# A change to a kernel

A Trainium2 kernel in raw Bass. Each change is traced through the code before it is run; then its result is given, and at the end why.

## The kernel

This version passes the check below. Parts that the changes do not touch are left out, as marked.

~~~python
from contextlib import ExitStack
import concourse.bass as bass
from concourse import mybir
ALU = mybir.AluOpType
ACT = mybir.ActivationFunctionType
AX = mybir.AxisListType
F32 = mybir.dt.float32
BF16 = mybir.dt.bfloat16
I32 = mybir.dt.int32
U8 = mybir.dt.uint8
P = 128
EPS = 1e-5
SLOPE = 0.2
BIG = 1.0e30
SKIP = 1.0e6
G = 7
class Tally:
    def __init__(self, eng, sem):
        self.eng, self.sem, self.n = eng, sem, 0
    def of(self, ins):
        ins.then_inc(self.sem, 1)
        self.n += 1
        return ins
    def wait(self, n=None):
        self.eng.wait_ge(self.sem, self.n if n is None else n)
    def step(self, ins):
        self.of(ins)
        self.wait()
def graph_layers(nc, x, src, dst, ea, typ, w_node, b_node, w_edge, b_edge, w_msg, b_msg, w_rel, att_q,
                 att_k, bias, out):
    N, D = x.shape
    E = src.shape[0]
    R = w_rel.shape[1]
    TL = -(-E // P)
    NG = TL // G
    EP = P * TL
    QF, LAST = E // P, E % P
    GD = G * D
    HALVES = ((0, 512), (512, GD))
    SL = TL
    FULL, REST = E // SL, E % SL
    assert D == P and TL % G == 0 and NG % 2 == 0 and QF == TL - 1 and 0 < LAST < P
    assert FULL == P - 1 and 0 < REST < SL
    BR = 10
    BC = N // P // BR
    BREM = N - BC * BR * P
    assert BREM <= P and (N // P) % BR == 0
    SLOTS = 3
    K_A = 3
    K_H = [K_A + NG, K_A + NG + 2 + 10]
    K_M = [K_H[0] + 2, K_H[1] + 3]
    K_E = [K_M[0] + 10, BC + 1]
    HA = (7, 5)
    N0 = [(h + 1) * (R - 1) + 2 for h in HA]
    PIECES = 7
    N1 = [n + 2 * (PIECES - 1) + 8 for n in N0]
    N_S = [{N1[j] + s * (NG * (R - 1) - 1 - N1[j]) // HA[j]: s for s in range(HA[j])} for j in range(2)]
    CARRIES = ("turn", "turn", "max", None, "sum", "whole")
    W = 2 * BR + 2 * G
    XD, XS = 2 * BR, 2 * BR + G
    assert K_E[0] == K_H[1] and 0 < K_E[1] - K_M[1] < NG
    x1_table = nc.dram_tensor("x1_table", (EP, D), F32).ap()
    h1_table = nc.dram_tensor("h1_table", (EP, D), F32).ap()
    typ_rows = nc.dram_tensor("typ_rows", (TL, P), U8).ap()
    same_rows = nc.dram_tensor("same_rows", (TL, P), U8).ap()
    alpha_rows = nc.dram_tensor("alpha_rows", (TL, P), F32).ap()
    with ExitStack() as ctx:
        def sb(name, shape, dt=F32):
            return ctx.enter_context(nc.sbuf_tensor(name, shape, dt))
        def sem(name):
            return ctx.enter_context(nc.semaphore(name))
        xs = sb("xs", [P, TL, D])
        ys = sb("ys", [P, TL, D])
        xd = sb("xd", [P, TL, D])
        work = sb("work", [P, 2, GD])
        stage = sb("stage", [P, SLOTS * BR * D])
        opT = sb("opT", [P, 2, GD])
        typB = sb("typB", [P, 2, GD], U8)
        sameB = sb("sameB", [P, 2, GD], U8)
        wr = sb("wr", [P, R, D])
        q8c = sb("q8c", [P, TL, R])
        q8r = sb("q8r", [TL, R, P])
        mixed = sb("mixed", [P, 2, P])
        identS = sb("identS", [P, P + 2])
        carryF = sb("carryF", [TL, TL])
        carryB = sb("carryB", [TL, TL])
        relu_row = sb("relu_row", [P, 2, P])
        turn = sb("turn", [P, P + 1])
        far = sb("far", [1, TL])
        kpad = sb("kpad", [P, 2 * TL - 1])
        wqk = sb("wqk", [P, 2, R])
        qk = sb("qk", [P, 2, 2])
        k1col = sb("k1col", [P, 1])
        bcol = sb("bcol", [P, 8])
        first = sb("first", [P, 1])
        tail = sb("tail", [P, 1])
        skip = sb("skip", [P, 2])
        keep = sb("keep", [TL, 2])
        epsc = sb("epsc", [P, 1])
        srcI = sb("srcI", [P, TL], I32)
        dstG = sb("dstG", [P, TL], I32)
        outI = sb("outI", [P, TL], I32)
        posI = sb("posI", [P, TL], I32)
        src1 = sb("src1", [P, TL])
        rcpC = sb("rcpC", [P, TL])
        same, nxt, pre, suf, gate, rcp, qR, t0, keyed = (sb("r_" + n, [TL, P]) for n in
                                                          ("same", "next", "pre", "suf", "gate", "rcp", "q", "t0", "keyed"))
        lg_a, fm_a, mx_a = (sb("r_" + n, [P, P]) for n in ("lg", "fm", "m"))
        colbf = sb("colbf", [P, 2, SL + 1], BF16)
        st = sb("st", [P, 2, W, 6])
        sm = sb("sm", [P, 2, W, 2])
        df = sb("df", [P, 2, W])
        rs = sb("rs", [P, 2, W])
        nm = sb("nm", [P, 2, W])
        ps_y = ctx.enter_context(nc.psum_tensor("ps_y", [P, 2, 1024], F32))
        ps_t = ctx.enter_context(nc.psum_tensor("ps_t", [P, 1024], F32))
        ps_k = ctx.enter_context(nc.psum_tensor("ps_k", [P, 512], F32))
        ps_s = ctx.enter_context(nc.psum_tensor("ps_s", [P, 512], F32))
        ident = identS[:, 1:P + 1]
        sd = df
        m_node, m_edge = mixed[:, 0, :], mixed[:, 1, :]
        hot = mixed[0:TL].rearrange("p a b -> p (a b)").bitcast(U8).rearrange("p (r e) -> p r e", e=P)
        lg, fm, mx = (a[0:TL, :] for a in (lg_a, fm_a, mx_a))
        lgC, fmC, mxC = (a[:, 0:TL] for a in (lg_a, fm_a, mx_a))
        S0 = 6 * G
        def scr(n, width=1):
            return xd[:, S0 + n:S0 + n + width, :].rearrange("p a b -> p (a b)")
        srcR, typR, dstR, prevR, nextR = (scr(n)[0:TL, :].bitcast(I32) for n in range(5))
        dstS, aboveS, diffS, lowS = (scr(5 + n)[:, 0:SL].bitcast(I32) for n in range(4))
        srcF, dstF, outF = (scr(9 + n)[0:TL, :] for n in range(3))
        w_sm = scr(12, 3).rearrange("p (a b) -> p a b", a=3)
        w_mT = scr(15)
        diags = scr(16, 2)[0:TL, 0:2 * TL]
        spread = scr(18, 2)[0:TL, :]
        typ8, same8 = (scr(21 + n)[0:TL, 0:P // 4].bitcast(U8) for n in range(2))
        ones = scr(55)
        wT = xd[:, S0 + 23:S0 + 23 + 2 * R, :]
        w_all = xd[:, S0 + 23 + 2 * R:S0 + 23 + 4 * R, :]
        srcB = work[:, 0, :].bitcast(I32)
        stepT = work[:, 1, 0:GD // 2].bitcast(BF16)
        hits = work[:, 1, GD // 2:GD // 2 + G * SL // 2].bitcast(BF16).rearrange("p (t c) -> p t c", c=SL)
        def slot(c):
            b = c % SLOTS
            return stage[:, b * BR * D:(b + 1) * BR * D].rearrange("p (r d) -> p r d", d=D)
        def grp(t, g):
            return t[:, g * G:g * G + G, :]
        def cols_of(t, g):
            return grp(t, g).rearrange("p a b -> p (a b)")
        def grpc(t, g):
            return t[:, g * G:g * G + G]
        def home(n):
            g = n // (R - 1)
            return n % 2 if g == 0 else n % 3 if n % 3 < 2 else 1 + g
        def masked(n):
            return work[:, home(n), :] if home(n) < 2 else cols_of(xs, home(n) - 2)
        def earlier_use(n):
            return max((m for m in range(n) if home(m) == home(n)), default=None)
        def back(t):
            return ps_s[:, t * P:(t + 1) * P] if t < 4 else ps_k[:, (t - 4) * P:(t - 3) * P]
        def wide(ap, n):
            return ap.unsqueeze(2).to_broadcast([ap.shape[0], ap.shape[1], n])
        def mid(ap, n):
            return ap.unsqueeze(1).to_broadcast([ap.shape[0], n, ap.shape[1]])
        src_in = sem("src_in"); idx_in = sem("idx_in"); par_in = sem("par_in"); w0_in = sem("w0_in"); w1_in = sem("w1_in")
        ea_in = [sem(f"ea_in{c}") for c in range(NG // 2)]
        flags_out = sem("flags_out"); srcB_in = sem("srcB_in")
        typB_in = [sem(f"typB_in{u}") for u in range(2)]
        sameB_in = [sem(f"sameB_in{u}") for u in range(2)]
        bulk_in = [sem(f"bulk_in{b}") for b in range(SLOTS)]
        bulk_out = [sem(f"bulk_out{b}") for b in range(SLOTS)]
        xs_in = [[sem(f"xs_in{j}{u}") for u in range(2)] for j in range(3)]
        xd_in = [sem(f"xd_in{u}") for u in range(2)]
        tab_out = [[sem(f"tab_out{j}{u}") for u in range(2)] for j in range(2)]
        rows_out = sem("rows_out")
        skips = sem("skips"); consts = sem("consts"); fills = sem("fills")
        src_f = sem("src_f"); src_T = sem("src_T"); src_r = sem("src_r"); flags_f = sem("flags_f")
        dst_f = sem("dst_f"); dst_T = sem("dst_T"); dst_r = sem("dst_r")
        diag_r = sem("diag_r"); diag_p = sem("diag_p"); deg_r = sem("deg_r"); deg_T = sem("deg_T")
        wmT_p = sem("wmT_p"); wmT_s = sem("wmT_s"); wrT_p = sem("wrT_p"); wrT_s = sem("wrT_s")
        bsum_r = sem("bsum_r"); mix_p = sem("mix_p"); mix_s = sem("mix_s"); c_r = sem("c_r")
        wqk_p = sem("wqk_p"); wqk_s = sem("wqk_s"); prol_d = sem("prol_d"); k_r = sem("k_r")
        pro = sem("dve_steps")
        b_sum = sem("b_sum"); b_sd = sem("b_sd"); b_rs = sem("b_rs"); b_norm1 = sem("b_norm1"); b_norm2 = sem("b_norm2")
        p_step = sem("p_step"); p_row = sem("p_row"); p_ready = sem("p_ready")
        a_T = sem("a_T"); a_Ts = sem("a_Ts"); a_msg = sem("a_msg"); a_ys = sem("a_ys"); a_scan = sem("a_scan")
        a_norm = sem("a_norm")
        x_T = sem("x_T"); x_used = sem("x_used")
        f_sum = sem("f_sum"); f_sd = sem("f_sd"); f_rs = sem("f_rs")
        f_rows = [sem(f"f_rows{j}") for j in range(3)]
        f_q = [sem(f"f_q{j}") for j in range(2)]; f_qs = [sem(f"f_qs{j}") for j in range(2)]
        q_T = sem("q_T"); q_used = sem("q_used")
        cy_in = sem("cy_in"); cy_ps = sem("cy_ps")
        w_diff = sem("w_diff")
        m_T = [sem(f"m_T{j}") for j in range(2)]; m_Ts = [sem(f"m_Ts{j}") for j in range(2)]
        m_mask = [sem(f"m_mask{j}") for j in range(2)]; m_used = [sem(f"m_used{j}") for j in range(2)]
        m_ys = [sem(f"m_ys{j}") for j in range(2)]; m_k = [sem(f"m_k{j}") for j in range(2)]
        s_arg = [sem(f"s_arg{j}") for j in range(2)]; s_exp = [sem(f"s_exp{j}") for j in range(2)]
        s_alpha = [sem(f"s_alpha{j}") for j in range(2)]
        k_read = [sem(f"k_read{j}") for j in range(2)]
        al_out = sem("al_out"); al_in = [sem(f"al_in{i}") for i in range(NG - min(HA))]
        g_mul = [sem(f"g_mul{j}") for j in range(2)]
        g_scan = [sem(f"g_scan{j}") for j in range(2)]; g_act = [sem(f"g_act{j}") for j in range(2)]
        g_T = [sem(f"g_T{j}") for j in range(2)]; last_used = sem("last_used")
        refill = sem("refill")
        x_bulk = x[0:BC * BR * P].rearrange("(p r) d -> p r d", p=P)
        o_bulk = out[0:BC * BR * P].rearrange("(p r) d -> p r d", p=P)
        x1_rows = x1_table.rearrange("(t p) d -> p t d", p=P)
        h1_rows = h1_table.rearrange("(t p) d -> p t d", p=P)
        src_pad = src.unsqueeze(0)
        typ_flat = typ_rows.rearrange("t p -> (t p)").unsqueeze(0)
        same_flat = same_rows.rearrange("t p -> (t p)").unsqueeze(0)
        alpha_flat = alpha_rows.rearrange("t p -> (t p)").unsqueeze(0)
        def part(j, s):
            return int(s >= HA[j])
        def alpha_at(j, s):
            i = s - HA[j] * part(j, s)
            earlier = [(jj, ss) for jj in range(2) for ss in range(NG)
                       if ss - HA[jj] * part(jj, ss) == i and (jj, ss) <= (j, s)]
            return al_in[i], 16 * len(earlier)
        Q16 = QF // 16 * 16
        BLOCKS = ((0, Q16), (Q16, QF))
        WHOLE = ((0, 112), (112, FULL))
        N_IDX = 4 + 3 + 3 + 3 + 3 + 2
        N_PAR = 15
        block = ctx.enter_context(nc.Block())
        @block.sync
        def _(sp):
            def load_rows(dest, v, s):
                for lo, hi in BLOCKS:
                    sp.dma_start(dest[lo:hi, :], v[lo * P:hi * P].rearrange("(t p) -> t p", p=P)).then_inc(s, 16)
                sp.dma_start(dest[QF:TL, 0:LAST], v[QF * P:E].unsqueeze(0)).then_inc(s, 16)
            def src_spread(g):
                if (g + 1) * GD <= E:
                    sp.dma_start(srcB, src_pad[:, g * GD:(g + 1) * GD].to_broadcast([P, GD])).then_inc(srcB_in, 16)
                    return
                real = E - g * GD
                sp.dma_start(srcB[:, 0:real], src_pad[:, g * GD:E].to_broadcast([P, real])).then_inc(srcB_in, 16)
                sp.dma_start(srcB[:, real:GD], src_pad[:, 0:GD - real].to_broadcast([P, GD - real])).then_inc(srcB_in, 16)
            def same_spread(n):
                g = n % NG
                sp.dma_start(sameB[:, n % 2, :], same_flat[:, g * GD:(g + 1) * GD].to_broadcast([P, GD])).then_inc(sameB_in[n % 2], 16)
            def typ_spread(n):
                g = n % NG
                sp.dma_start(typB[:, n % 2, :], typ_flat[:, g * GD:(g + 1) * GD].to_broadcast([P, GD])).then_inc(typB_in[n % 2], 16)
            def edges(c):
                t0_, t1_ = 2 * c * G, min(2 * (c + 1) * G, QF)
                sp.dma_start(ys[:, t0_:t1_, :], ea[t0_ * P:t1_ * P].rearrange("(t p) d -> p t d", p=P)).then_inc(ea_in[c], 16)
                if t1_ == QF:
                    sp.dma_start(ys[0:LAST, QF, :], ea[QF * P:E]).then_inc(ea_in[c], 16)
                    sp.dma_start(ys[LAST:P, QF, :], ea[0:P - LAST]).then_inc(ea_in[c], 16)
            def bulk_step(k):
                b = (k - 1) % SLOTS
                sp.wait_ge(b_norm2, k)
                sp.dma_start(o_bulk[:, (k - 1) * BR:k * BR, :], slot(b)).then_inc(bulk_out[b], 16)
                if k + SLOTS - 1 > BC:
                    return
                sp.wait_ge(bulk_out[b], 16 * ((k - 1) // SLOTS + 1))
                if k + SLOTS - 1 == BC:
                    sp.dma_start(slot(b)[0:BREM, 0, :], x[BC * BR * P:N]).then_inc(bulk_in[b], 16)
                    return
                c = k + SLOTS - 1
                sp.dma_start(slot(b), x_bulk[:, c * BR:(c + 1) * BR, :]).then_inc(bulk_in[b], 16)
            load_rows(srcR, src, src_in)
            sp.dma_start(srcR[QF:TL, LAST:P], src[0:P - LAST].unsqueeze(0)).then_inc(src_in, 16)
            src_spread(0)
            sp.wait_ge(fills, 5)
            load_rows(dstR, dst, idx_in)
            sp.dma_start(prevR[0:1, 1:P], dst[0:P - 1].unsqueeze(0)).then_inc(idx_in, 16)
            sp.dma_start(prevR[1:QF, :], dst[P - 1:QF * P - 1].rearrange("(t p) -> t p", p=P)).then_inc(idx_in, 16)
            sp.dma_start(prevR[QF:TL, 0:LAST], dst[QF * P - 1:E - 1].unsqueeze(0)).then_inc(idx_in, 16)
            for lo, hi in BLOCKS:
                sp.dma_start(nextR[lo:hi, :], dst[lo * P + 1:hi * P + 1].rearrange("(t p) -> t p", p=P)).then_inc(idx_in, 16)
            sp.dma_start(nextR[QF:TL, 0:LAST - 1], dst[QF * P + 1:E].unsqueeze(0)).then_inc(idx_in, 16)
            for lo, hi in WHOLE:
                sp.dma_start(dstS[lo:hi, :], dst[lo * SL:hi * SL].rearrange("(p t) -> p t", t=SL)).then_inc(idx_in, 16)
            sp.dma_start(dstS[FULL:P, 0:REST], dst[FULL * SL:E].unsqueeze(0)).then_inc(idx_in, 16)
            for lo, hi in WHOLE:
                sp.dma_start(aboveS[lo + 1:hi + 1, :], dst[lo * SL:hi * SL].rearrange("(p t) -> p t", t=SL)).then_inc(idx_in, 16)
            load_rows(typR, typ, idx_in)
# ... lines 280 to 282 left out
                sp.dma_start(slot(c), x_bulk[:, c * BR:(c + 1) * BR, :]).then_inc(bulk_in[c], 16)
            sp.wait_ge(flags_f, 1)
            sp.dma_start(typ_rows, typ8).then_inc(flags_out, 16)
            sp.dma_start(same_rows, same8).then_inc(flags_out, 16)
            sp.wait_ge(p_step, 1)
            src_spread(1)
            sp.wait_ge(flags_out, 32)
            same_spread(0)
            same_spread(1)
            for c in range(2, SLOTS):
                sp.dma_start(slot(c), x_bulk[:, c * BR:(c + 1) * BR, :]).then_inc(bulk_in[c], 16)
            for k in range(1, K_A):
                bulk_step(k)
            edges(1)
            typ_spread(0)
            typ_spread(1)
            sp.dma_start(wr[:], w_rel[0].rearrange("r f g -> f r g")).then_inc(w0_in, 16)
            for g in range(NG + 1):
                if 0 < g < NG - 1:
                    sp.wait_ge(p_step, g + 1)
                    src_spread(g + 1)
                if g % 2 and g // 2 + 2 < NG // 2:
                    edges(g // 2 + 2)
                if g < NG:
                    sp.wait_ge(a_scan, g + 1)
                    same_spread(g + 2)
                if g:
                    sp.wait_ge(f_rows[0], g)
                    sp.dma_start(grp(x1_rows, g - 1), grp(xd, g - 1)).then_inc(tab_out[0][(g - 1) % 2], 16)
                    bulk_step(K_A + g - 1)
            def alpha_spread(j, half):
                lo, hi = (HA[j], NG) if half else (0, HA[j])
                sp.wait_ge(s_alpha[j], half + 1)
                sp.dma_start(alpha_rows[lo * G:hi * G, :] if not half else alpha_rows, lg[lo * G:hi * G, :] if not half else lg).then_inc(al_out, 16)
                sp.wait_ge(al_out, 16 * (2 * j + half + 1))
                sp.wait_ge(m_T[j], hi)
                for g in range(lo, hi):
                    sp.dma_start(cols_of(xs, g), alpha_flat[:, g * GD:(g + 1) * GD].to_broadcast([P, GD])).then_inc(alpha_at(j, g)[0], 16)
            def sums_step(j, g):
                sp.wait_ge(g_scan[j], g + 1)
                n = (1 + j) * NG + g + 2
                if n < 3 * NG:
                    same_spread(n)
            def h1_store(g):
                sp.wait_ge(f_rows[1], g + 1)
                sp.dma_start(grp(h1_rows, g), grp(ys, g)).then_inc(tab_out[1][g % 2], 16)
            for j in range(2):
                for k in range(K_H[j], K_M[j]):
                    bulk_step(k)
                for g in range(NG):
                    if K_M[j] + g < K_E[j]:
                        bulk_step(K_M[j] + g)
                    if j == 1 and K_M[j] + g == K_E[j]:
                        sp.wait_ge(b_norm2, BC + 1)
                        sp.dma_start(out[BC * BR * P:N], slot(BC)[0:BREM, 0, :]).then_inc(bulk_out[BC % SLOTS], 16)
                    for r in range(1, R):
                        n = g * (R - 1) + r - 1
                        if n == N0[j] + 2 * (PIECES - 1):
                            alpha_spread(j, 0)
                        if n in N_S[j]:
                            sums_step(j, N_S[j][n])
                            if j == 0 and N_S[j][n]:
                                h1_store(N_S[j][n] - 1)
                    sp.wait_ge(m_mask[j], (g + 1) * (R - 1))
                    n = j * NG + g + 2
                    if n < 2 * NG:
                        typ_spread(n)
                if j == 0:
                    h1_store(HA[0] - 1)
                    sp.wait_ge(m_used[0], NG * (R - 1))
                    sp.dma_start(wr[:], w_rel[1].rearrange("r f g -> f r g")).then_inc(w1_in, 16)
                alpha_spread(j, 1)
                for g in range(HA[j], NG):
                    sums_step(j, g)
                    if j == 0:
                        h1_store(g)
        @block.gpsimd
        def _(pool):
            nc.gpsimd.memset(dstR, N).then_inc(fills, 1)
            nc.gpsimd.memset(prevR, -1).then_inc(fills, 1)
            nc.gpsimd.memset(nextR, -1).then_inc(fills, 1)
            nc.gpsimd.memset(dstS, N).then_inc(fills, 1)
            nc.gpsimd.memset(aboveS, -1).then_inc(fills, 1)
            nc.gpsimd.memset(ones, 1.0).then_inc(consts, 1)
            nc.gpsimd.memset(epsc[:], EPS).then_inc(consts, 1)
            nc.gpsimd.memset(identS[:], 0.0).then_inc(consts, 1)
            nc.gpsimd.memset(turn[:], 0.0).then_inc(consts, 1)
            nc.gpsimd.memset(kpad[:], 0.0).then_inc(consts, 1)
            for j in range(2):
                nc.gpsimd.memset(skip[:, j:j + 1], 0.0).then_inc(consts, 1)
            pool.wait_ge(consts, 7)
            for j in range(2):
                nc.gpsimd.affine_select(out=skip[:, j:j + 1], in_=skip[:, j:j + 1], compare_op=ALU.is_ge, fill=-BIG,
                                        base=HA[j] * G - 1, pattern=[[0, 1]], channel_multiplier=-1).then_inc(skips, 1)
            nc.gpsimd.affine_select(out=identS[:], in_=identS[:], compare_op=ALU.not_equal, fill=1.0, base=1,
                                    pattern=[[-1, P + 2]], channel_multiplier=1).then_inc(consts, 1)
            def gather(g, buf, table, idx, sems, bound=None):
                u = g % 2
                if g >= 2:
                    pool.wait_ge(sems[u], 16 * G * (g // 2))
                for t in range(g * G, g * G + G):
                    extra = {} if bound is None else dict(bounds_check=bound, oob_is_err=False)
                    nc.gpsimd.indirect_dma_start(
                        out=buf[:, t, :], out_offset=None, in_=table,
                        in_offset=bass.IndirectOffsetOnAxis(ap=idx[:, t:t + 1], axis=0), **extra).then_inc(sems[u], 16)
            pool.wait_ge(src_r, 1)
            for g in range(NG):
                if g == 1:
                    pool.wait_ge(c_r, 1)
                elif g:
                    pool.wait_ge(a_scan, g - 1)
                gather(g, xs, x, srcI, xs_in[0])
                if g == 0:
                    pool.wait_ge(dst_r, 1)
                elif g == 1:
                    pool.wait_ge(a_ys, 1)
                if g * G + G > S0 and (g - 1) * G + G <= S0:
                    pool.wait_ge(prol_d, 1)
                    pool.wait_ge(flags_out, 32)
                    pool.wait_ge(mix_s, 2)
                    pool.wait_ge(wqk_s, 1)
                gather(g, xd, x, dstG, xd_in)
            for j in range(2):
                pool.wait_ge(p_ready, 1)
                if j == 1:
                    for g in range(NG):
                        pool.wait_ge(g_mul[0], g + 1)
                        nc.gpsimd.tensor_copy(grp(xs, g), mid(relu_row[:, 0, :], G)).then_inc(refill, 1)
                for u in range(2):
                    pool.wait_ge(tab_out[j][u], 16 * NG // 2)
                for g in range(NG):
                    pool.wait_ge((a_norm, refill)[j], g + 1)
                    gather(g, xs, (x1_table, h1_table)[j], posI, xs_in[j + 1], EP - 1)
            for b in range(SLOTS):
                pool.wait_ge(bulk_out[b], 16 * len(range(b, BC + 1, SLOTS)))
            for g in range(NG):
                pool.wait_ge(f_rows[2], g + 1)
                for t in range(g * G, g * G + G):
                    nc.gpsimd.indirect_dma_start(
                        out=out, out_offset=bass.IndirectOffsetOnAxis(ap=outI[:, t:t + 1], axis=0),
                        in_=xd[:, t, :], in_offset=None, bounds_check=N - 1, oob_is_err=False).then_inc(rows_out, 16)
            pool.wait_ge(rows_out, 16 * TL)
        @block.tensor
        def _(pe):
            identQ = ident[0:TL, 0:TL]
            pe.wait_ge(consts, 8)
            pe.wait_ge(src_f, 1)
            pe.transpose(ps_s[:, 0:TL], srcF, identQ).then_inc(src_T, 1)
            pe.wait_ge(dst_f, 1)
            pe.transpose(ps_t[:, 512:512 + TL], dstF, identQ)
            pe.transpose(ps_t[:, 512 + P:512 + P + TL], outF, identQ).then_inc(dst_T, 1)
            pe.wait_ge(diag_r, 1)
            pe.matmul(ps_k[0:TL, P:P + 2 * TL], ones[0:TL, 0:TL], diags, start=True, stop=True).then_inc(diag_p, 1)
            pe.wait_ge(par_in, 16 * N_PAR)
            pe.transpose(ps_t[:, 0:P], w_sm[:, 0, :], ident).then_inc(wmT_p, 1)
            for a in range(2 * R):
                mm = pe.transpose(ps_y[:, a // R, a % R * P:(a % R + 1) * P], w_all[:, a, :], ident)
            mm.then_inc(wrT_p, 1)
            pe.wait_ge(wmT_s, 1)
            pe.matmul(ps_t[:, P:2 * P], w_sm[:, 1, :], w_mT, start=True, stop=True)
            pe.matmul(ps_t[:, 2 * P:3 * P], w_sm[:, 2, :], w_mT, start=True, stop=True)
            pe.wait_ge(bsum_r, 1)
            pe.matmul(ps_t[:, 3 * P:3 * P + 1], w_mT, bcol[:, 2:3], start=True, stop=True).then_inc(mix_p, 1)
            uses = [0]
            def carry_product(mat, rhs, n):
                uses[0] += 1
                pe.wait_ge(cy_in, uses[0])
                pe.matmul(ps_s[0:TL, 0:n], mat[:], rhs, start=True, stop=True).then_inc(cy_ps, 1)
            def carry_turn():
                uses[0] += 1
                pe.wait_ge(cy_in, uses[0])
                pe.transpose(ps_s[:, 0:P], turn[:, 0:P], ident).then_inc(cy_ps, 1)
            carry_product(carryF, t0[:, P - 1:P], 1)
            pe.wait_ge(deg_r, 1)
            pe.transpose(ps_s[:, 3 * P:3 * P + TL], rcp[:], identQ).then_inc(deg_T, 1)
            pe.wait_ge(mix_s, 2)
            turned = [0]
            def turn_group(buf, g):
                pe.wait_ge(a_Ts, turned[0])
                for t in range(g * G, g * G + G):
                    mm = pe.transpose(ps_t[:, (t - g * G) * P:(t - g * G + 1) * P], buf[:, t, :], ident)
                mm.then_inc(a_T, 1)
                turned[0] += 1
            def query_scores(j, g, ready, n):
                pe.wait_ge(ready, n)
                if g:
                    pe.wait_ge(f_qs[j], g)
                for t in range(G):
                    mm = pe.matmul(ps_k[:, 3 * P + t * R:3 * P + (t + 1) * R], ys[:, g * G + t, :], wqk[:, j, :], start=True, stop=True)
                mm.then_inc(f_q[j], 1)
            def positions(g):
                pe.wait_ge(p_step, g + 1)
                for t in range(G):
                    o = ps_y[:, 1, t * P:t * P + SL + 1]
                    pe.matmul(o, stepT[:, t * P:(t + 1) * P], colbf[:, 0, :], start=True, stop=False)
                    mm = pe.matmul(o, stepT[:, t * P:(t + 1) * P], colbf[:, 1, :], start=False, stop=True)
                mm.then_inc(p_row, 1)
            def turn_xs(g):
                pe.wait_ge(xs_in[0][g % 2], (g // 2 + 1) * (16 * G))
                turn_group(xs, g)
            def messages(g):
                if g % 2 == 0:
                    pe.wait_ge(ea_in[g // 2], 16 if g < NG - 2 else 48)
                turn_group(ys, g)
                pe.wait_ge(a_Ts, turned[0])
                if g:
                    pe.wait_ge(a_ys, g)
                for lo, hi in HALVES:
                    pe.matmul(ps_y[:, 0, lo:hi], m_node, opT[:, 0, lo:hi], start=True, stop=False)
                    mm = pe.matmul(ps_y[:, 0, lo:hi], m_edge, opT[:, 1, lo:hi], start=False, stop=True)
                mm.then_inc(a_msg, 1)
            def rows_scores(g):
                pe.wait_ge(f_rows[0], g + 1)
                turn_group(xd, g)
                pe.wait_ge(x_used, min(g + 2, NG))
                query_scores(0, g, a_Ts, turned[0])
            pe.wait_ge(wrT_s, 1)
            pe.wait_ge(c_r, 1)
# ... lines 501 to 527 left out
            def ps_t_free(*until):
                for s_, n in held[0]:
                    pe.wait_ge(s_, n)
                held[0] = until
            def layer(j):
                def turn_rows(g):
                    pe.wait_ge(xs_in[j + 1][g % 2], (g // 2 + 1) * (16 * G))
                    ps_t_free((m_Ts[j], g + 1))
                    for t in range(G):
                        mm = pe.transpose(ps_t[:, t * P:(t + 1) * P], xs[:, g * G + t, :], ident)
                    mm.then_inc(m_T[j], 1)
# ... lines 539 to 551 left out
                def carry(p):
                    kind = CARRIES[p] if p < len(CARRIES) else None
                    if kind == "turn":
                        carry_turn()
                    elif kind == "max":
                        carry_product(carryB, mx[:, 0:1], 1)
                    elif kind == "sum":
                        carry_product(carryF, fm[:, P - 1:P], 1)
                    elif kind == "whole":
                        carry_product(carryB, rcp[:, 0:1], 1)
# ... lines 562 to 579 left out
                def key_scores(g):
                    h = part(j, g)
                    first, last = (HA[j] * G, TL - 1) if h else (0, HA[j] * G - 1)
                    pe.wait_ge(m_ys[j], g + 1)
                    if g == HA[j]:
                        pe.wait_ge(k_read[j], 1)
                    for t in range(g * G, g * G + G):
                        mm = pe.matmul(ps_k[0:TL, h * P:(h + 1) * P], kpad[:, TL - 1 - t:2 * TL - 1 - t], ys[:, t, :],
                                       start=(t == first), stop=(t == last), skip_group_check=True)
                    if g * G + G - 1 == last:
                        mm.then_inc(m_k[j], 1)
# ... lines 591 to 620 left out
            def copy(o, i_):
                return a.activation(o, i_, ACT.Copy)
            def out_of_psum(o, i_, producer, n, done):
                act.wait_ge(producer, n)
                copy(o, i_).then_inc(done, 1)
# ... lines 626 to 646 left out
            def root(k, lo, hi):
                h = k % 2
                return a.activation(sd[:, h, lo:hi], df[:, h, lo:hi], ACT.Sqrt, bias=epsc[:, 0:1], scale=1.0 / D)
            def bulk_norm(k, half, rows=range(BR)):
                h, c, done = k % 2, k - half, (b_norm1, b_norm2)[half]
                for r in rows:
                    n = half * BR + r
                    ins = a.activation(slot(c)[:, r, :], slot(c)[:, r, :], ACT.Identity,
                                       bias=nm[:, h, n:n + 1], scale=rs[:, h, n:n + 1])
                if rows[-1] == BR - 1:
                    ins.then_inc(done, 1)
            def bulk_step(k, first=True, second=True):
                act.wait_ge(b_sum, k + 1)
                root(k, 0 if first else BR, 2 * BR if second else BR).then_inc(b_sd, 1)
                act.wait_ge(b_rs, k + 1)
                if first:
                    bulk_norm(k, 0)
                if second:
                    bulk_norm(k, 1)
            def norm_rows(buf, g, h, o, done):
                for t in range(G):
                    ins = a.activation(buf[:, g * G + t, :], buf[:, g * G + t, :], ACT.Identity,
                                       bias=nm[:, h, o + t:o + t + 1], scale=rs[:, h, o + t:o + t + 1])
                ins.then_inc(done, 1)
            def query_scores_out(j, g):
                out_of_psum(grp(q8c, g), ps_k[:, 3 * P:3 * P + G * R].rearrange("p (t r) -> p t r", r=R), f_q[j], g + 1, f_qs[j])
            turned = [0]
            def turned_out(o):
                turned[0] += 1
                out_of_psum(o, ps_t[:, 0:GD], a_T, turned[0], a_Ts)
            def messages_out(g):
                act.wait_ge(a_msg, g + 1)
                a.activation(cols_of(ys, g), ps_y[:, 0, 0:GD], ACT.Identity, bias=bcol[:, 4:5]).then_inc(a_ys, 1)
# ... lines 680 to 716 left out
                def rows_T(g):
                    if g >= 2:
                        act.wait_ge(m_mask[j], (g - 1) * (R - 1))
                        act.wait_ge(m_used[j], (g - 1) * (R - 1))
                    out_of_psum(opT[:, g % 2, :], ps_t[:, 0:GD], m_T[j], g + 1, m_Ts[j])
                def products_out(g):
                    out_of_psum(cols_of(ys, g), ps_y[:, g % 2, 0:GD], m_used[j], (g + 1) * (R - 1), m_ys[j])
                for k in range(K_H[j], K_M[j]):
                    bulk_step(k)
                def relu_sums(g):
                    act.wait_ge(g_scan[j], g + 1)
                    a.activation(cols_of(ys, g), cols_of(ys, g), ACT.Relu, bias=bcol[:, 5 + j:6 + j]).then_inc(g_act[j], 1)
                def h1_out(g):
                    act.wait_ge(g_T[0], g + 1)
                    copy(cols_of(ys, g), ps_t[:, 0:GD]).then_inc(f_rows[1], 1)
                    copy(grp(q8c, g), ps_t[:, GD:GD + G * R].rearrange("p (t r) -> p t r", r=R)).then_inc(f_qs[1], 1)
                def last_norm(g):
                    act.wait_ge(f_sum, g + 1)
                    root(g, XD, XD + G).then_inc(f_sd, 1)
                    act.wait_ge(f_rs, g + 1)
                    norm_rows(xd, g, g % 2, XD, f_rows[2])
# ... lines 738 to 766 left out
        def _(dve):
            v = nc.vector
            T = Tally(dve, pro)
            STT, TT, TS = v.scalar_tensor_tensor, v.tensor_tensor, v.tensor_scalar
# ... lines 771 to 804 left out
            def spread_steps(g):
                dve.wait_ge(srcB_in, 16 * (g + 1 if g < NG - 1 else g + 2))
                TS(stepT, srcB, first[:, 0:1], None, ALU.is_ge).then_inc(p_step, 1)
# ... lines 808 to 819 left out
            def hand_over():
                uses[0] += 1
                dve.sem_inc(cy_in, 1)
            def take():
                dve.wait_ge(cy_ps, uses[0])
            def carried():
                hand_over()
                take()
# ... lines 828 to 844 left out
            def sums(k, lo, hi):
                stats, s2, d = (a[:, k % 2, lo:hi] for a in (st, sm, df))
                T.wait()
                T.of(TT(s2, stats[:, :, 1:3], stats[:, :, 4:6], ALU.add))
                T.step(TT(d, stats[:, :, 1], stats[:, :, 4], ALU.subtract))
                T.step(STT(d, d, 32.0, d, ALU.mult, ALU.mult))
                return TT(d, d, s2[:, :, 1], ALU.add)
            def scales(k, lo, hi):
                dev, s2, r_, n_ = (a[:, k % 2, lo:hi] for a in (sd, sm, rs, nm))
                T.step(v.reciprocal(r_, dev))
                return STT(n_, s2[:, :, 0], -0.5, r_, ALU.mult, ALU.mult)
            def bulk_first(k, rows=range(BR)):
                dve.wait_ge(bulk_in[k % SLOTS], 16 * (k // SLOTS + 1))
                for r in rows:
                    T.of(v.bn_stats(st[:, k % 2, r, :], slot(k)[:, r, :]))
            def bulk_shift(k):
                dve.wait_ge(b_norm1, k)
                T.of(TT(slot(k - 1), slot(k - 1), mid(relu_row[:, 1, :], BR), ALU.add))
            def bulk_second(k, rows=range(BR)):
                for r in rows:
                    if r == 0:
                        T.wait()
                    T.of(v.bn_stats(st[:, k % 2, BR + r, :], slot(k - 1)[:, r, :]))
            def bulk_sums(k, lo=0, hi=2 * BR):
                sums(k, lo, hi).then_inc(b_sum, 1)
            def bulk_scales(k, lo=0, hi=2 * BR):
                dve.wait_ge(b_sd, k + 1)
                scales(k, lo, hi).then_inc(b_rs, 1)
            def bulk_step(k, first=True, second=True):
                if first:
                    bulk_first(k)
                if second:
                    bulk_shift(k)
                    bulk_second(k)
                bulk_sums(k, 0 if first else BR, 2 * BR if second else BR)
                bulk_scales(k, 0 if first else BR, 2 * BR if second else BR)
            def bulk_piece(n, k):
                if n < 2:
                    bulk_first(k, range(n * BR // 2, (n + 1) * BR // 2))
                elif n == 2:
                    bulk_shift(k)
                elif n < 5:
                    bulk_second(k, range((n - 3) * BR // 2, (n - 2) * BR // 2))
                elif n == 5:
                    bulk_sums(k)
                elif n == 7:
                    bulk_scales(k)
            def row_stats(buf, g, h, o):
                for t in range(G):
                    T.of(v.bn_stats(st[:, h, o + t, :], buf[:, g * G + t, :]))
            def search(g, between):
                dve.wait_ge(p_row, g + 1)
                rows = ps_y[:, 1, :].rearrange("p (t c) -> p t c", c=P)[:, 0:G, :]
                mine = wide(grpc(src1, g), SL)
                T.of(TS(grpc(mxC, g), rows[:, :, SL], float(SL), None, ALU.mult))
                for n, (op, o, red) in enumerate(((ALU.is_le, fmC, ALU.add), (ALU.is_equal, lgC, ALU.max))):
                    T.of(TT(hits, rows[:, :, 0:SL], mine, op))
                    found = T.n
                    between(2 * n)
                    T.wait(found)
                    T.of(v.tensor_reduce(grpc(o, g), hits, AX.X, red))
                    found = T.n
                    between(2 * n + 1)
                    T.wait(found)
            def running_sums(g, n, done):
                dve.wait_ge(sameB_in[n % 2], 16 * (n // 2 + 1))
                ins = scan(cols_of(ys, g), sameB[:, n % 2, :], cols_of(ys, g), tail[:, 0:1] if g else 0.0, ALU.mult, ALU.add)
                if g < NG - 1:
                    T.step(ins)
                    ins = v.tensor_copy(tail[:], ys[:, g * G + G - 1, P - 1:P])
                ins.then_inc(done, 1)
            bulk_step(0, second=False)
            for k in range(1, K_A):
                bulk_step(k)
            for g in range(NG):
                u = g % 2
                k = K_A + g
                h = k % 2
                dve.wait_ge(a_ys, g + 1)
                running_sums(g, g, a_scan)
                row_stats(xs, g, h, XS)
                bulk_first(k)
                dve.wait_ge(x_T, g + 1)
                dve.wait_ge(xd_in[u], (g // 2 + 1) * (16 * G))
                for t in range(G):
                    c = g * G + t
                    T.of(STT(xd[:, c, :], back(t), rcpC[:, c:c + 1], xd[:, c, :], ALU.mult, ALU.add))
                T.wait()
                dve.sem_inc(x_used, 1)
                row_stats(xd, g, h, XD)
                search(g, lambda n: bulk_shift(k) if n == 0 else bulk_second(k, range((n - 1) * 4, min(n * 4, BR))))
                sums(k, 0, W).then_inc(b_sum, 1)
                if g < NG - 1:
                    spread_steps(g + 1)
                else:
                    T.step(TT(fmC, fmC, mxC, ALU.add))
                    T.step(TS(lgC, lgC, -SKIP, SKIP - SL - 1.0, ALU.mult, ALU.add))
                    T.step(TT(lgC, lgC, fmC, ALU.add))
                    T.step(v.tensor_copy(posI[:], lgC))
                    dve.sem_inc(p_ready, 1)
                dve.wait_ge(b_sd, k + 1)
                scales(k, 0, W).then_inc(b_rs, 1)
            for r in range(R):
                T.of(TS(hot[:, r, :], rcp[:], float(r), None, ALU.is_equal))
            for j in range(2):
                for k in range(K_H[j], K_M[j]):
                    bulk_step(k)
                if j == 1:
                    T.step(v.tensor_copy(kpad[:, TL - 1:TL], k1col[:]))
                    dve.sem_inc(k_r, 1)
                dve.wait_ge((w0_in, w1_in)[j], 16)
                T.step(TT(wr[:, 1:R, :], wr[:, 1:R, :], mid(wr[:, 0, :], R - 1), ALU.subtract))
                dve.sem_inc(w_diff, 1)
                T.step(TS(t0[:], nxt[:], -1.0, 1.0, ALU.mult, ALU.add))
                dve.wait_ge(q_T, j + 1)
                T.step(TT(q8r[:], ps_y[0:TL, 1, :].rearrange("p (r e) -> p r e", e=P), mid(t0[:], R), ALU.mult))
                dve.sem_inc(q_used, 1)
                for r in range(R):
                    T.of(scan(q8r[:, r, ::-1], nxt[:, ::-1], q8r[:, r, ::-1], 0.0, ALU.mult, ALU.add))
                T.wait()
                hand_over()
                def own_queries():
                    take()
                    for r in range(R):
                        T.of(STT(q8r[:, r, :], suf[:], ps_s[0:TL, r:r + 1], q8r[:, r, :], ALU.mult, ALU.add))
                    T.wait()
                    T.step(TT(q8r[:], q8r[:], hot[:], ALU.mult))
                    T.step(v.tensor_reduce(qR[:], q8r[:].rearrange("p r e -> p e r"), AX.X, ALU.add))
                def chain(p, half):
                    if p == 0:
                        dve.wait_ge(m_k[j], half + 1)
                        if half:
                            dve.wait_ge(al_out, 16 * (2 * j + 1))
                            T.step(TT(keyed[:], keyed[:], ps_k[0:TL, P:2 * P], ALU.add))
                            T.step(STT(lg, keyed[:], SLOPE, keyed[:], ALU.mult, ALU.max))
                        else:
                            T.step(TT(keyed[:], qR[:], ps_k[0:TL, 0:P], ALU.add))
                            dve.sem_inc(k_read[j], 1)
                            T.step(STT(lg, keyed[:], SLOPE, keyed[:], ALU.mult, ALU.max))
                            dve.wait_ge(skips, 2)
                            T.step(TS(lg, lg, skip[0:TL, j:j + 1], None, ALU.add))
                        T.step(scan(fm, gate[:], lg, -BIG, ALU.add, ALU.max))
                        T.step(v.tensor_copy(turn[0:TL, 0:1], fm[:, P - 1:P]))
                        hand_over()
                    elif p == 1:
                        take()
                        T.of(scan(turn[0:1, 1:TL + 1], far[0:1, :], ps_s[0:1, 0:TL], -BIG, ALU.add, ALU.max))
                        T.step(v.memset(turn[0:1, 0:1], -BIG))
                        hand_over()
                    elif p == 2:
                        take()
                        T.step(v.tensor_copy(mx[:, 0:1], ps_s[0:TL, 0:1]))
                        T.step(scan(fm, gate[:], lg, mx[:, 0:1], ALU.add, ALU.max))
                        T.step(TT(t0[:], nxt[:], fm, ALU.mult))
                        T.step(TT(t0[:], fm, t0[:], ALU.subtract))
                        T.step(scan(mx[:, ::-1], nxt[:, ::-1], t0[:, ::-1], 0.0, ALU.mult, ALU.add))
                        hand_over()
                    elif p == 3:
                        take()
                        T.step(STT(mx, suf[:], ps_s[0:TL, 0:1], mx, ALU.mult, ALU.add))
                        if half:
                            T.of(TT(keep[:, 0:1], keep[:, 0:1], mx[:, P - 1:P], ALU.subtract))
                        else:
                            T.of(v.tensor_copy(keep[:, 0:1], mx[:, P - 1:P]))
                        T.step(TT(lg, lg, mx, ALU.subtract))
                        dve.sem_inc(s_arg[j], 1)
                    elif p == 4:
                        dve.wait_ge(s_exp[j], half + 1)
                        T.step(scan(fm, same[:], lg, 0.0, ALU.mult, ALU.add))
                        hand_over()
                    elif p == 5:
                        take()
                        T.step(STT(fm, pre[:], ps_s[0:TL, 0:1], fm, ALU.mult, ALU.add))
                        T.step(TT(t0[:], nxt[:], fm, ALU.mult))
                        T.step(TT(t0[:], fm, t0[:], ALU.subtract))
                        T.step(scan(rcp[:, ::-1], nxt[:, ::-1], t0[:, ::-1], 0.0, ALU.mult, ALU.add))
                        hand_over()
                    elif p == 6:
                        take()
                        T.step(STT(rcp[:], suf[:], ps_s[0:TL, 0:1], rcp[:], ALU.mult, ALU.add))
                        T.step(TS(rcp[:], rcp[:], 1e-16, None, ALU.add))
                        if not half:
                            T.step(v.tensor_copy(keep[:, 1:2], rcp[:, P - 1:P]))
                        T.step(v.reciprocal(rcp[:], rcp[:]))
                        T.step(TT(lg, lg, rcp[:], ALU.mult))
                        dve.sem_inc(s_alpha[j], 1)
                def own_part():
                    T.step(TT(keep[:, 1:2], keep[:, 1:2], rcp[:, P - 1:P], ALU.mult))
                    T.step(TT(keep[:, 1:2], keep[:, 1:2], keep[:, 0:1], ALU.mult))
                    carried()
                    T.step(TT(tail[:], tail[:], ps_s[:, 0:1], ALU.mult))
                def weighted(g):
                    dve.wait_ge(*alpha_at(j, g))
                    TT(cols_of(ys, g), cols_of(xs, g), cols_of(ys, g), ALU.mult).then_inc(g_mul[j], 1)
                    dve.wait_ge(g_mul[j], g + 1)
                    running_sums(g, (1 + j) * NG + g, g_scan[j])
                def last_rows(g):
                    dve.wait_ge(g_T[1], g + 1)
                    T.step(TT(cols_of(xd, g), ps_t[:, 0:GD], cols_of(xd, g), ALU.add))
                    dve.sem_inc(last_used, 1)
                    row_stats(xd, g, g % 2, XD)
                    sums(g, XD, XD + G).then_inc(f_sum, 1)
                def last_scales(g):
                    dve.wait_ge(f_sd, g + 1)
                    scales(g, XD, XD + G).then_inc(f_rs, 1)
                for g in range(NG):
                    k = K_M[j] + g
                    m = j * NG + g
                    dve.wait_ge(m_Ts[j], g + 1)
                    dve.wait_ge(typB_in[m % 2], 16 * (m // 2 + 1))
                    piece = bulk_piece if k < K_E[j] else lambda n, k: None
                    piece(0, k)
                    for r in range(1, R):
                        n = g * (R - 1) + r - 1
                        if earlier_use(n) is not None:
                            dve.wait_ge(m_used[j], earlier_use(n) + 1)
                        STT(masked(n), typB[:, m % 2, :], float(r), opT[:, g % 2, :],
                            ALU.is_equal, ALU.mult).then_inc(m_mask[j], 1)
                        piece(r, k)
                        if n >= N0[j] and (n - N0[j]) % 2 == 0:
                            chain((n - N0[j]) // 2, 0)
                        if n in N_S[j]:
                            weighted(N_S[j][n])
                        if j == 1 and n - 4 in N_S[j]:
                            last_rows(N_S[j][n - 4])
                        if j == 1 and n - 5 in N_S[j]:
                            last_scales(N_S[j][n - 5])
                    if g == 2:
                        own_queries()
                    if j == 1 and k == K_E[j]:
                        bulk_step(BC + 1, first=False)
                for p in range(PIECES):
                    chain(p, 1)
# ... lines 1078 to 1086 left out
_INS = ['x', 'src', 'dst', 'edge_attr_128', 'edge_type_8', 'L0_gnn_W_node', 'L0_gnn_b_node', 'L0_gnn_W_edge',
        'L0_gnn_b_edge', 'L0_gnn_W_msg', 'L0_gnn_b_msg', 'L1_gnn_W', 'L1_gnn_att_q', 'L1_gnn_att_k', 'L1_gnn_bias']
def kernel(**inputs):
# ... lines 1090 to 1094 left out
    for name in _INS:
        a = np.ascontiguousarray(inputs[name])
        arrays[f"in_{name}"] = a
        args.append(nc.dram_tensor(f"in_{name}", a.shape, mybir.dt.from_np(a.dtype), kind="ExternalInput").ap())
    args.append(nc.dram_tensor("out_0", inputs["x"].shape, F32, kind="ExternalOutput").ap())
# ... lines 1100 to 1103 left out
~~~

## The check

Each version is built for the chip and then run in the instruction-level simulator with its race detector on. The run must end, and the outputs must be finite and agree with the reference within bounds. A version can fail by a data race, a semaphore race, a deadlock, NaN or inf, wrong values, a read of memory that it has not written, or a refusal by the build. The simulator fills memory that was never written with NaN and refuses most reads of bytes that still belong to an earlier tile.

## Change 1, to the kernel above

~~~diff
--- before.py
+++ after.py
@@ -171,7 +171,7 @@
         xs_in = [[sem(f"xs_in{j}{u}") for u in range(2)] for j in range(3)]
         xd_in = [sem(f"xd_in{u}") for u in range(2)]
         tab_out = [[sem(f"tab_out{j}{u}") for u in range(2)] for j in range(2)]
-        rows_out = sem("rows_out")
+        rows_out = sem("rows_out"); rested = sem("rested")
         skips = sem("skips"); consts = sem("consts"); fills = sem("fills")
         src_f = sem("src_f"); src_T = sem("src_T"); src_r = sem("src_r"); flags_f = sem("flags_f")
         dst_f = sem("dst_f"); dst_T = sem("dst_T"); dst_r = sem("dst_r")
@@ -385,6 +385,13 @@
                     nc.gpsimd.indirect_dma_start(
                         out=buf[:, t, :], out_offset=None, in_=table,
                         in_offset=bass.IndirectOffsetOnAxis(ap=idx[:, t:t + 1], axis=0), **extra).then_inc(sems[u], 16)
+            rests = [0]
+            def rest():
+                for _ in range(3):
+                    if rests[0]:
+                        pool.wait_ge(rested, rests[0])
+                    nc.gpsimd.memset(qR[:, 0:56].bitcast(U8), 0).then_inc(rested, 1)
+                    rests[0] += 1
             pool.wait_ge(src_r, 1)
             for g in range(NG):
                 if g == 1:
@@ -392,6 +399,7 @@
                 elif g:
                     pool.wait_ge(a_scan, g - 1)
                 gather(g, xs, x, srcI, xs_in[0])
+                rest()
                 if g == 0:
                     pool.wait_ge(dst_r, 1)
                 elif g == 1:
~~~

### Trace

1. The diff, hunk by hunk.
- Hunk 1 adds one semaphore, `rested`.
- Hunk 2 defines `rest()` in the GpSimd block: three `memset(qR[:, 0:56].bitcast(U8), 0)`, each incrementing `rested` by 1, each after the first preceded by `pool.wait_ge(rested, rests[0])`. It touches the SBUF tensor `qR`, shape `[TL, P]` fp32. No PSUM bank is touched.
- Hunk 3 calls `rest()` once per trip of the first `for g in range(NG)` loop, after `gather(g, xs, x, srcI, xs_in[0])`.

2. Sizes. `K_E[1] = BC + 1`, `K_H[0] = 3 + NG`, `K_H[1] = NG + 15`, `K_M[1] = NG + 18`. E is not printed. The asserts give `NG` even, and `TL = 7 * NG` must be at most 128 for `[TL, P]` tiles. `FULL == 127` with `SL = TL` is consistent with this. `w_all` ends at row `S0 + 23 + 4R` and `ones` is at `S0 + 55 = 97`; `float(r)` over `edge_type_8` gives R = 8, so 42 + 23 + 32 = 97, in agreement. Row 97 needs TL ≥ 98, so NG is 14, 16 or 18. NG = 14 is used below; the argument holds for the others.

3. Is the operand legal? `qR` is SBUF, so the ban on PSUM for GpSimd does not apply. 56 fp32 columns become 224 U8 elements per partition, starting at partition 0, byte 0 of a 512-byte row, which is in bounds. The Trainium skill, "SBUF — State Buffer", states that a 1-byte dtype may start anywhere. The kernel already builds U8 views of fp32 slices (`typ8`, `hot`). A memset reads nothing, so no unwritten byte is read.

4. Semaphore count. The named list gives roughly 130 semaphores, against 256 in hardware. Whether the builder has a lower ceiling, the Trainium skill does not say; one more is small growth.

5. `rested` by hand. Trip g = 0: memset 1 with no wait, value 1; wait ≥ 1, memset 2; wait ≥ 2, memset 3. Trip 1: waits ≥ 3, 4, 5. Trip 7: waits ≥ 21, 22, 23. Trip 13: waits ≥ 39, 40, 41, final value 42. Can different increments meet one wait? Only one memset is in flight at a time, since each waits for all earlier ones, so wait n is met by memset n alone. The same waits order the write-after-write on `qR` between memsets. Every wait depends on GpSimd's own earlier instruction, so no cycle forms.

6. Neighbours on GpSimd. The gathers before and after read `srcI`, `dstG`, `x` and write `xs`, `xd`; none overlaps `qR`, which has its own `sb` allocation. The memsets may be delayed by the port shared with DVE, which costs time only.

7. Other accesses of `qR`. Printed: the write `T.step(v.tensor_reduce(qR[:], q8r[:]..., ALU.add))` in `own_queries()` at g == 2 of layer j, and the read `TT(keyed[:], qR[:], ps_k[0:TL, 0:P], ALU.add)` in `chain(0, 0)`. With R = 8, `N0[0] = 58`, which falls in g = 8, after the write at g = 2. The reduce rewrites all of `qR`, so zeros written earlier are harmless.

8. Is the last memset (42) ordered before that reduce? The memsets 1 to 41 are complete before memset 42 issues. No line waits for `rested` ≥ 42. The chain from GpSimd onward is: memset 42, then `gather(13, xd, ...)` issued on the same queue, whose completion raises `xd_in[1]`; DVE waits `dve.wait_ge(xd_in[u], (g // 2 + 1) * (16 * G))` = 784 at g = 13, and reaches `own_queries()` later. This chain passes through queue order from a memset to a DMA. The Trainium skill, "GPSIMD Engine Reference", warns that consecutive Pool instructions are not a barrier between Q7 cores: a core starts the next instruction while others may still be writing. GpSimd does not wait for memset 42 before it issues the gather, so completion of the gather is not taken to show that all cores finished memset 42. `a_scan`, `xs_in`, `m_Ts` and `refill` (j = 1 only) add no wait on `rested`. Formally the write of `qR` bytes 0 to 223 by memset 42 and the DVE reduce in layer 0 are unordered.

9. Lines 771 to 844 of the DVE prologue and parts of back_rows, kernel, layer and products are left out; any use of `qR` there is not assumed.

10. Weighing. Build, bounds, semaphore values and deadlock close cleanly. In real time memset 42 ends long before the reduce, so values stay right. The remaining fault is the missing completion edge of step 8: the increment to 42 is never waited on, and only issue order links it to DVE. The passing code waits on semaphores (`fills`, `consts`, `skips`) for its GpSimd memsets and selects, and this write has none. The race detector is expected to report the memset against the reduce on `qR`; a pass would need it to credit queue order through the DMA.

Verdict before the run: it fails with a data race (chance of passing: 42 in 100).

### Result

The version failed with a data race.

~~~text
RaceCondition: Single-core race (core 0)
WRITE(r_q) without proper synchronization with prior op WRITE(r_q) which is Pool instruction #251, but this WRITE is only synchronized with Pool instructions through #250.
Prior Instruction I-1232 :  PL Memset wait:S[rested]>=41 out=[dt.uint8@r_q_set:[[512, 98], [1, 224]]] mode=Const constant=0  update:S[rested]++1
Current Instruction I-8071 : DVE TensorReduce wait:S[dve_steps]>=986 out=[dt.float32@r_q_set:[[128, 98], [1, 128]]] in=[dt.float32@q8r_set:[[1024, 98], [1, 128], [128, 8]]] op=AluOpType.add axis=AxisListType.X  update:S[dve_steps]++1
~~~

## Trying a fix

Step 8 found this fault: I-1232, waiting `rested` >= 41, is memset 42, Pool #251, and I-8071 is the reduce into `qR`, covered only through #250. `own_queries()` must wait for 42; placed there, the wait orders the very write that overlaps.

~~~diff
--- before.py
+++ after.py
@@ -978,4 +978,5 @@
                     T.wait()
                     T.step(TT(q8r[:], q8r[:], hot[:], ALU.mult))
+                    dve.wait_ge(rested, 3 * NG)
                     T.step(v.tensor_reduce(qR[:], q8r[:].rearrange("p r e -> p e r"), AX.X, ALU.add))
                 def chain(p, half):
~~~

The message's 98 partitions give NG = 14, so 3 * NG = 42, the final value of `rested`; reaching it needs every memset complete. Memset 42 is queued before `gather(13, xd, ...)`, which DVE already waits for, so the wait adds no deadlock. The semaphore never rises again, and layer 1 finds it at 42. The remaining risk is a left-out use of `qR` that the first race hid. Chance of passing: 93 in 100.

The patched version passed the check.

The run confirms that the added wait closes the reported race and leaves no other fault that the check reports; the patched version was not run on a chip. The patch cures the fault, since the reduce now follows the completion of every memset. All three memsets per trip stay, and layer 1 finds the count already reached. A wait for `rests[0]` on GpSimd at the end of `rest()` is another place, not tried.

## Why change 1 failed

A later write on another engine needs a semaphore path from the completion of the earlier write, and queue order on Pool into a later DMA is not one. The message bears this out, and the page that step 8 names agrees: an instruction's completion gates only those who wait on its semaphore. Before the change no printed Pool instruction wrote `qR`.

On a chip a late memset would zero 224 bytes per row of the query scores, but much work lies between the two writes; harm is not shown (not run).

The trace in hindsight. Step 8 decided it, and it holds: nothing waits for the last count, and only queue order into later gathers links the last memset to DVE.

Step 2 inferred R = 8 from the input name and the scratch layout and used NG = 14; the 98 partitions and the count of 8 in `q8r_set` confirm both. Step 4's semaphore ceiling was left open and is settled by the build succeeding. Step 9 left the unprinted DVE prologue aside, and the reported pair does not need it. Step 10's doubt is settled: the detector does not credit queue order through the DMA. Its claim that values stay right on timing is not run.

To carry over. When a change adds a chain of GpSimd writes in which each waits for the one before, check who waits for the final count before another engine touches those bytes. The completion of a DMA issued later on the same queue does not stand for it, unless GpSimd passed a wait that proves that last write complete or an explicit drain before it issued the DMA.
